# A change to a kernel

A Trainium2 kernel in raw Bass. Each change is traced through the code before it is run; then its result is given, and at the end why.

## The inputs

The reference program's inputs, by name, type and shape:

~~~text
x: float32 [3125, 256]
src: int32 [50000]
dst: int32 [50000]
edge_weight: float32 [50000]
L0_gnn_fc_w: float32 [3, 256, 256]
L0_gnn_fc_b: float32 [3, 256]
L0_gnn_ch_w: float32 [3, 4, 64, 64]
L0_gnn_ch_b: float32 [3, 4, 64]
L0_gnn_mlp_w: float32 [256, 768]
L0_gnn_mlp_b: float32 [256]
L1_gnn_theta_w: float32 [256, 256]
L1_gnn_theta_b: float32 [256]
L1_gnn_phi_w: float32 [256, 256]
L1_gnn_phi_b: float32 [256]
L2_gnn_W: float32 [256, 256]
L2_gnn_a_left: float32 [8, 32]
L2_gnn_a_right: float32 [8, 32]
L3_gnn_thetas: float32 [3, 256, 256]
L3_gnn_phis: float32 [3, 256, 256]
L3_gnn_gammas: float32 [3, 256]
L3_gnn_betas: float32 [3, 256]
~~~

## The kernel

This version passes the check below. Parts that the changes do not touch are left out, as marked.

~~~python
import concourse.bass as bass
from concourse import mybir
from contextlib import ExitStack, contextmanager
F32 = mybir.dt.float32
BF16 = mybir.dt.bfloat16
F16 = mybir.dt.float16
I32 = mybir.dt.int32
ALU = mybir.AluOpType
ACT = mybir.ActivationFunctionType
AX = mybir.AxisListType
ds = bass.ds
P = 128
N = 3125
E = 50000
D = 256
NT = (N + P - 1) // P
NP = NT * P
LAST = N - (NT - 1) * P
GT = 4
NG = -(-E // (P * GT))
SETS = 6
DEEP = 2 * SETS
ET = NG * GT
EP = ET * P
CHAIN = ET
# ... lines 26 to 28 left out
HEADS = 8
TW = D + HEADS
RW = D + 2 * HEADS
# ... lines 32 to 36 left out
LAYERS = 3
# ... lines 38 to 42 left out
        self.eng, self.sem, self.n, self.turn, self.per, self.at = eng, sem, 0, 0, 0, 0
# ... lines 44 to 61 left out
        self.turn, self.per, self.n = 0, 0, start + turns * per
# ... lines 63 to 80 left out
        self.sem, self.before = sem, 0
# ... lines 82 to 85 left out
class Stage:
# ... lines 87 to 89 left out
    def sem(self, name):
        self.sems.append(self.stack.enter_context(self.nc.semaphore(f"{self.name}_{name}")))
        return self.sems[-1]
# ... lines 93 to 96 left out
        before, Stage.used = Stage.used, sorted(s.num for s in self.sems)
# ... lines 98 to 109 left out
def build(nc, a, out):
    top = ExitStack()
    Stage.used = []
    with top:
# ... lines 114 to 118 left out
        def carve(base, *wanted):
            at, made = 0, []
            for shape, dt in wanted:
                n = 1
                for k in shape:
                    n *= k
                words = n if dt in (F32, I32) else -(-n // 2)
                v = base[:, at:at + words]
                if dt != F32:
                    v = v.bitcast(dt)
                names = "abcd"[:len(shape)]
                if len(shape) > 1:
                    v = v.rearrange(f"p ({' '.join(names)}) -> p {' '.join(names)}", **dict(zip(names, shape)))
                made.append(v)
                at += words
            assert at <= base.shape[1], (at, base.shape)
            return made
        X = sb("X", [P, NT, D])
        ARENA = sb("ARENA", [P, NT * 3 * RW])
        AGW_BASE = ARENA[:, 0:NT * RW]
        AGW = AGW_BASE.rearrange("p (t d) -> p t d", d=RW)
        AGG = AGW[:, :, 0:D]
        C = ARENA[:, NT * RW:NT * 2 * RW].rearrange("p (t d) -> p t d", d=RW)
        YBASE = ARENA[:, NT * 2 * RW:NT * 3 * RW]
# ... lines 143 to 153 left out
        HB = 14
# ... lines 155 to 163 left out
        NST, LOWE = sb("NST", [P, ET]), sb("LOWE", [P, ET])
# ... lines 165 to 170 left out
        before = sb("before", [P, P])
# ... lines 172 to 174 left out
        GW = sb("GW", [P, LAYERS, 2, D])
        GB = sb("GB", [P, LAYERS, D])
        TURNED = sb("TURNED", [P, (3 * LAYERS + 3) * 2 * D])
        MW, TH1, DF1, W2, TH3, DF3 = carve(TURNED, ((LAYERS, 2, D), F32), *[((2, D), F32)] * 3, *[((LAYERS, 2, D), F32)] * 2)
# ... lines 179 to 183 left out
        SRCI, BYSRC = sb("SRCI", [P, ET], I32), sb("BYSRC", [P, ET], I32)
# ... lines 185 to 214 left out
        def setup():
            whole, part = E // CHAIN, E % CHAIN
# ... lines 217 to 227 left out
            steps = ET // HB
            half = steps // 2
            u = NODE_UNROLL
            with Stage(nc, "set") as st:
# ... lines 232 to 234 left out
                (zeroed, filled, prev_in, padded, blank, src_in, dst_in, w_in, gcn_in, x_in, rest_in, cast_dst,
                 hot_sem, made, held, summed, wide, gw_made, gw_moved, chain,
                 spread_sem, picked, rooted, masks, xturned, xt, product, scaled, done, stored, row_stored) = (st.sem(n) for n in names)
# ... lines 238 to 242 left out
                def _(eng):
# ... lines 244 to 261 left out
                    eng.memset(misc[0:1, 0:RW], 0.0).then_inc(zeroed, 1)
                    eng.memset(low_sent, LOW).then_inc(zeroed, 1)
                    eng.wait_ge(zeroed, 8)
                    eng.memset(sent[0:1, D + HEADS:RW], LOW).then_inc(zeroed, 1)
# ... lines 266 to 271 left out
                def _(eng):
                    def edges(columns, flat, sem):
                        eng.dma_start(columns[0:whole, :], flat[0:whole * CHAIN].rearrange("(p t) -> p t", t=CHAIN)).then_inc(sem, 16)
                        eng.dma_start(columns[whole:whole + 1, 0:part], flat[whole * CHAIN:E].rearrange("(o t) -> o t", o=1)).then_inc(sem, 16)
# ... lines 276 to 309 left out
                    for k in range(NT // u):
                        eng.wait_ge(done, (k + 1) * u)
                        eng.dma_start(T[k * u * P:(k + 1) * u * P, :].rearrange("(t p) d -> p t d", p=P),
                                      AGG[:, k * u:(k + 1) * u, :]).then_inc(stored, 16)
# ... lines 314 to 318 left out
                def _(eng):
# ... lines 320 to 359 left out
                    def multiply(t, slot, _):
                        eng.wait_ge(xt, t + 1)
                        if t < 4:
                            eng.wait_ge(held, steps + 2)
                            eng.wait_ge(gw_moved, 2 * LAYERS)
                        else:
                            eng.wait_ge(scaled, t - 3)
                        for k in range(2):
                            last = eng.matmul(wide_ps[:, t % 4, 0:D], XT[:, slot, k * P:(k + 1) * P], GW[:, 0, k, :],
                                              start=k == 0, stop=k == 1)
                        last.then_inc(product, 1)
                    pipelined(NT, u, eng, (turn, 2), (multiply, 0), flat=True)
                @block.vector
                def _(eng):
                    c = Count(eng, chain)
                    eng.memset(SRCI[pads, part:ET], N).then_inc(padded, 1)
                    eng.memset(dst_i[pads, part:ET], N).then_inc(padded, 1)
                    eng.memset(WE[pads, part:ET], 0.0).then_inc(padded, 1)
# ... lines 378 to 406 left out
                    eng.wait_ge(summed, steps + 1)
# ... lines 408 to 437 left out
                def _(eng):
                    eng.wait_ge(dst_in, 32)
                    eng.wait_ge(padded, 4)
                    eng.activation(DSTF[:, :], dst_i, ACT.Copy).then_inc(cast_dst, 1)
                    eng.sem_inc(held, 2)
                    def hold(first, turns):
                        with eng.Fori(0, turns) as i:
                            for b in range(2):
                                n = i * 2 + (first + b)
                                eng.wait_ge(made, n + 3)
                                eng.activation(HIST[0:HI, ds(n * HB, HB), :],
                                               wide_ps[0:HI, b, 0:HB * LO].rearrange("p (k l) -> p k l", l=LO), ACT.Copy).then_inc(held, 1)
                    hold(0, half // 2)
                    for l in range(LAYERS):
                        eng.wait_ge(gw_made, 2 * l + 1)
                        eng.activation(GW[:, l], wide_ps[:, 2, :].rearrange("p (k d) -> p k d", k=2), ACT.Copy).then_inc(gw_moved, 1)
                        eng.wait_ge(gw_made, 2 * l + 2)
                        eng.activation(GB[:, l, :], wide_ps[:, 3, 0:D], ACT.Copy).then_inc(gw_moved, 1)
# ... lines 456 to 458 left out
                    def take(t, slot, _):
# ... lines 460 to 462 left out
                        eng.activation(XT[:, slot, :], cols[:, t % 3, 0:D], ACT.Copy).then_inc(xt, 1)
                    def scale(t, slot, _):
# ... lines 465 to 469 left out
                        eng.activation(TMP[:, slot, :], wide_ps[:, t % 4, 0:D], ACT.Copy, scale=norm_out[:, t:t + 1]).then_inc(scaled, 1)
# ... lines 471 to 504 left out
        def mark(eng, first, flag, marked):
            for t in range(NT):
                eng.indirect_dma_start(flag, bass.IndirectOffsetOnAxis(ap=first[:, t:t + 1], axis=0),
                                       ones[:, 0:1], None, bounds_check=EP - 1, oob_is_err=False).then_inc(marked.sem, 16)
        def numbers_and_weights_beside(st, name):
            names = ("dhot", "dmade", "raw_in", "ph3_in", "ready", "wmade", "wmoved", "chain", "summed", "above", "spread",
                     "picked", "rooted", "over", "reached")
            (dhot, dmade, raw_in, ph3_in, ready, wmade, wmoved, chain, summed, above, spread_sem,
             picked, rooted, over, reached) = (st.sem(f"side_{n}") for n in names)
# ... lines 514 to 525 left out
            steps = NT // u
# ... lines 527 to 556 left out
            def on_vector(eng):
# ... lines 558 to 573 left out
                def chains(n, w, i):
# ... lines 575 to 585 left out
                    if i == steps:
                        eng.wait_ge(over, done + steps)
# ... lines 588 to 598 left out
                    if i == steps + 2:
                        eng.wait_ge(over, done + steps + 1)
# ... lines 601 to 653 left out
            def on_tensor(eng):
                def extras(g, q, turn):
# ... lines 656 to 670 left out
                    if chain_step(g) is not None:
# ... lines 672 to 680 left out
                        if i == steps + 1:
                            eng.wait_ge(reached, done + steps + 1)
# ... lines 683 to 696 left out
            def on_scalar(eng):
                def extras(g, q, turn):
                    j = turn_of(g - 1)
                    if j is not None:
                        eng.wait_ge(wmade, j + 1)
                        eng.activation(turns[j][1], wp[:, :].rearrange("p (k d) -> p k d", k=2), ACT.Copy).then_inc(wmoved, 1)
# ... lines 703 to 707 left out
        RANKS = ET // RB // 2
        def rank_beside(layer):
            first = (layer - 1) * RANKS
            steps = RANKS
            def beside(st, name):
                names = ("hot", "flipped", "taken", "met", "passed", "ranked")
                hot, flipped, taken, met, passed, ranked = (st.sem(n) for n in names)
# ... lines 715 to 718 left out
                def at(phase, fn):
# ... lines 720 to 723 left out
                def on_vector(eng):
                    eng.sem_inc(ranked, 2)
                    def one_hots(k, b):
# ... lines 727 to 729 left out
                    def places(k, b):
# ... lines 731 to 739 left out
                        eng.tensor_tensor(pos[:, ds((k + first) * RB, RB)], rank[:, 1, :], rank[:, 0, :], ALU.subtract).then_inc(ranked, 1)
# ... lines 741 to 761 left out
                def on_scalar(eng):
                    eng.sem_inc(taken, 1)
                    def take(k, b):
# ... lines 765 to 768 left out
                        eng.activation(rank_tf[0:HI, b, :], turned_hot[0:HI, 0, :], ACT.Copy).then_inc(taken, 1)
# ... lines 770 to 772 left out
        def order_beside(st, name):
            payload, placed, opened, summed, digits_chain = (st.sem(n) for n in ("payload", "placed", "opened", "summed", "digits"))
# ... lines 775 to 781 left out
            def on_vector(eng):
# ... lines 783 to 788 left out
                def one_hots(g, q, turn):
# ... lines 790 to 839 left out
        def node_products(name, stage, w1, out1, w2=None, out2=None, gather=None, table=None, table2=None, scatter=None, marks=None,
# ... lines 841 to 843 left out
            with Stage(nc, name) as st:
                names = ("staged", "turned", "xt", "made", "moved", "done", "chain", "passed", "stored", "selected", "crossed", "mended",
                         "ends_turned", "carried")
                staged, turned, xt, made, moved, done, chain, passed, stored, selected, crossed, mended, ends_turned, carried = (st.sem(n) for n in names)
                got = gathered[0:NT // u]
                if norm is not None:
                    added, aggregated, rooted, factors, apart = (
                        st.sem(n) for n in ("added", "aggregated", "rooted", "factors", "apart"))
# ... lines 852 to 857 left out
                if gather is not None or scatter is not None or marks is not None:
                    @block.gpsimd
                    def _(eng):
                        if gather is not None:
                            rows, index = gather
                            for t in range(NT):
                                got[t % u].arrived(eng, t // u)
                                eng.indirect_dma_start(AGG[:, t, :], None, rows,
                                                       bass.IndirectOffsetOnAxis(ap=index[:, t:t + 1], axis=0)).then_inc(got[t % u].sem, 16)
                        if marks is not None:
                            mark(eng, *marks, scatter_sem)
                        if scatter is not None:
                            source, rows, index = scatter
                            for t in range(NT):
                                eng.wait_ge(done, u + t + 1)
                                eng.indirect_dma_start(rows, bass.IndirectOffsetOnAxis(ap=index[:, t:t + 1], axis=0),
                                                       source[:, t, :], None, bounds_check=EP - 1, oob_is_err=False).then_inc(scatter_sem.sem, 16)
# ... lines 875 to 877 left out
                def _(eng):
# ... lines 879 to 917 left out
                    def ahead(t, slot, turn):
                        if gather is not None:
                            got[slot].arrived(eng, turn + 1)
                            eng.wait_ge(crossed, t + (u + 1))
                            eng.tensor_tensor(tile_of(AGG, t), xps[:, t % 2, 0:D], tile_of(AGG, t), ALU.add).then_inc(mended, 1)
# ... lines 923 to 974 left out
                def _(eng):
                    eng.sem_inc(xt, u)
                    if crossing:
                        eng.wait_ge(ends_turned, 2)
                        eng.activation(CARRY, mps[:, 1, 0:D], ACT.Copy).then_inc(carried, 1)
                    def ahead(t, slot, _):
                        eng.wait_ge(turned, t + (u + 1))
                        eng.wait_ge(made_free, t + 1)
                        eng.activation(C[:, t, 0:D] if keep_turned else XT[:, slot, :], tps[:, t % 2, 0:D], ACT.Copy).then_inc(xt, 1)
# ... lines 984 to 992 left out
                    def keep(t, slot, _):
                        eng.wait_ge(factors, t * 2 + 2)
                        eng.activation(tile_of(X, t), tile_of(X, t), ACT.Identity,
                                       bias=shift[:, slot:slot + 1], scale=factor[:, slot:slot + 1]).then_inc(staged, 1)
# ... lines 997 to 1017 left out
        def stage_gcn(layer):
            def stage(eng, t, slot, chain, staged):
                eng.scalar_tensor_tensor(TMP2[:, slot, :], tile_of(AGG, t), norm_in[:, ds(t, 1)], CHB[:, layer, :],
# ... lines 1021 to 1024 left out
        def gcn_table(layer):
            def out1(eng, t, slot, ps):
                return eng.activation(TMP[:, slot, :], ps, ACT.Copy, scale=norm_out[:, ds(t, 1)])
            def out2(eng, t, slot, ps, done):
                eng.tensor_tensor(tile_of(X, t), ps[:, D:2 * D], tile_of(X, t), ALU.add)
                eng.scalar_tensor_tensor(tile_of(AGG, t), GB[:, layer, :], norm_out[:, ds(t, 1)], TMP[:, slot, :],
                                         ALU.mult, ALU.add).then_inc(done, 1)
            return out1, out2
        def nothing_beside(st, name):
            return {}
        def edge_pass(name, index, ops, mask, weighted, beside=nothing_beside, picks=()):
            op0, op1 = ops
            sets = SETS if weighted or picks else DEEP
            U = 2 * sets
            more, = carve(AGW_BASE, ((SETS * GT, D), F32))
            def slot(g, k):
                at = g % sets * GT + k
# ... lines 1042 to 1048 stand in the diff
                got = gathered[0:sets]
                stored = [st.sem(f"stored{b}") for b in range(OB // 2)]
                moved, linked = (st.sem(n) for n in ("moved", "linked"))
                if weighted:
# ... lines 1053 to 1058 stand in the diff
                flat = side.get("flat", True)
                def beside_on(engine, eng):
                    return side[engine](eng) if engine in side else ([], [])
                block = st.block()
                @block.sync
                def _(eng):
                    def store(g, q, turn):
                        if g % 2:
                            eng.wait_ge(linked, g * GT + (GT + 8))
                            pair = O[:, g % OB - 1:g % OB + 1, :, :].rearrange("p g k d -> p (g k) d")
                            eng.dma_start(PRC[:, (g - 1) * GT:(g + 1) * GT, :], pair).then_inc(stored[g % OB // 2], 16)
                    early, late = beside_on("sync", eng)
                    pipelined(NG, U, eng, *early, (store, 0), *late, flat=flat)
                    for b in range(OB // 2):
                        eng.wait_ge(stored[b], 16 * -(-(NG // 2 - b) // (OB // 2)))
                @block.gpsimd
                def _(eng):
                    for g in range(NG):
                        q = g % sets
                        if g >= sets and weighted:
# ... lines 1079 to 1081 left out
                        for k in range(GT - (g in pick_of)):
                            t = g * GT + k
                            eng.indirect_dma_start(slot(g, k), None, T,
                                                   bass.IndirectOffsetOnAxis(ap=index[:, t:t + 1], axis=0)).then_inc(got[q].sem, 16)
                @block.tensor
                def _(eng):
                    def spread_nodes(i):
                        if i < len(picks):
                            eng.wait_ge(laid, i + 1)
                            if i >= 2:
                                eng.wait_ge(hots, (i - 1) * BITS)
                            eng.matmul(rows_ps[:, i % 2, 0:P], ones[:, :], diag[:, i % 2, :], start=True, stop=True).then_inc(spread, 1)
                    def pick(g, q, turn):
                        if g not in pick_of:
                            return
# ... lines 1097 to 1102 stand in the diff
                        for c in range(BITS):
# ... lines 1104 to 1110 stand in the diff
                    if steps:
                        pipelined(NG, U, eng, *steps, flat=flat)
                    if "tensor_end" in side:
                        side["tensor_end"](eng)
                @block.scalar
                def _(eng):
                    def move(g, q, turn):
                        got[g % sets].arrived(eng, dmas(g))
                        for h in range(2):
                            eng.wait_ge(linked, g * GT + (2 * h + 2))
                            bank = mv[:, 2 * (q % 2) + h, :]
                            for k in range(2):
# ... lines 1123 to 1130 stand in the diff
                def _(eng):
                    eng.sem_inc(linked, 8)
                    def link(g, q, turn):
                        for k in range(GT):
                            if k == 0 and g >= OB and g % 2 == 0:
                                eng.wait_ge(stored[g % OB // 2], g // OB * 16)
                            if not weighted:
                                if k == 0:
                                    got[g % sets].arrived(eng, dmas(g))
                                here = slot(g, k)
                                if k == GT - 1 and g in pick_of:
                                    eng.wait_ge(used, (pick_of[g] + 1) * BITS)
                                    here = made_ps[:, pick_of[g] % 4, 0:D]
# ... lines 1144 to 1153 left out
                    def lay_out(g, q, turn):
                        if g in pick_of:
# ... lines 1156 to 1158 left out
                            eng.tensor_scalar(diag[:, i % 2, :], ident[:, :], node_of[:, g:g + 1], None, ALU.mult).then_inc(laid, 1)
                    def one_hots(g, q, turn):
                        if g in pick_of:
                            i = pick_of[g]
                            eng.wait_ge(spread, i + 1)
                            for c in range(BITS):
                                if i >= 2:
                                    eng.wait_ge(used, (i - 2) * BITS + c + 1)
                                at = slice(c * CH, (c + 1) * CH)
                                eng.tensor_tensor(hot_rows[:, i % 2, at, :], rows_ps[:, i % 2, 0:P].unsqueeze(1).broadcast_to([P, CH, P]),
                                                  key[:, at].unsqueeze(2).broadcast_to([P, CH, P]), ALU.is_equal).then_inc(hots, 1)
                    if picks:
# ... lines 1171 to 1177 stand in the diff
                        side["vector_end"](eng)
            for q in range(sets):
                got[q].close(dmas(NG - 1 - (NG - 1 - q) % sets))
        CT = C[:, :, 0:D].rearrange("p t (k n) -> p t k n", k=2)
        BNS, BMV, BF = sb("BNS", [P, 2, 7, 6]), sb("BMV", [P, 2, 2]), sb("BF", [P, 2, 2])
        def batch_norm(name, layer, gather, w1=None, table=None, out_rows=None):
            u = NODE_UNROLL
            SELS, CARRY, HALVES = carve(GBASE, ((u, P), F32), ((D,), F32), ((2, P), F32))
            with Stage(nc, name) as st:
                names = ("chain", "selected", "crossed", "mended", "ends_turned", "carried", "turned", "evicted", "rooted", "normed",
                         "made", "moved", "stored", "spread", "rooted_rows", "scaled_rows", "done")
                (chain, selected, crossed, mended, ends_turned, carried, turned, evicted, rooted, normed,
                 made, moved, stored, spread, rooted_rows, scaled_rows, done) = (st.sem(n) for n in names)
# ... lines 1191 to 1195 left out
                def _(eng):
                    rows, index = gather
                    for t in range(NT):
                        got[t % u].arrived(eng, t // u)
                        eng.indirect_dma_start(AGG[:, t, :], None, rows,
                                               bass.IndirectOffsetOnAxis(ap=index[:, t:t + 1], axis=0)).then_inc(got[t % u].sem, 16)
                @block.tensor
                def _(eng):
# ... lines 1204 to 1212 left out
                    def turn(t):
# ... lines 1214 to 1217 left out
                        for k in range(2):
                            at = slice(k * P, (k + 1) * P)
                            eng.matmul(tps[:, t % 2, at], AGG[0:n, t, at], ident[0:n, :], start=True, stop=False)
                            last = eng.matmul(tps[:, t % 2, at], C[0:n, t, at], ident[0:n, :], start=False, stop=True)
# ... lines 1222 to 1239 left out
                def _(eng):
                    eng.wait_ge(ends_turned, 2)
                    eng.activation(CARRY, ps[:, 1, 0:D], ACT.Copy).then_inc(carried, 1)
# ... lines 1243 to 1248 left out
                    for c in range(NT // u):
                        for k in range(2):
                            tiles = CT[:, c * u:(c + 1) * u, k, :]
                            eng.activation(tiles, tiles, ACT.Relu, bias=BF[:, k, 1:2], scale=BF[:, k, 0:1]).then_inc(normed, 1)
                    if w1 is None:
                        for c in range(NT // u):
                            at = slice(c * u, (c + 1) * u)
                            eng.wait_ge(spread, c + 1)
                            eng.activation(RST[:, at], RST[:, at], ACT.Sqrt).then_inc(rooted_rows, 1)
                            eng.wait_ge(scaled_rows, c + 1)
                            for t in range(c * u, (c + 1) * u):
                                eng.activation(X[:, t, :], X[:, t, :], ACT.Identity, bias=NMR[:, t:t + 1], scale=RST[:, t:t + 1]).then_inc(done, 1)
                @block.vector
                def _(eng):
# ... lines 1263 to 1295 left out
                    c.link(eng.tensor_tensor(BF[:, :, 1], BETT[:, 2 * layer:2 * layer + 2], BF[:, :, 1], ALU.subtract))
                    eng.sem_inc(rooted, 1)
                    if w1 is not None:
                        for t in range(NT):
                            eng.wait_ge(made, t + 1)
                            eng.tensor_copy(AGG[:, t, :], ps[:, t % 4, 0:D]).then_inc(moved, 1)
                        return
                    def rows_of(k):
# ... lines 1304 to 1313 left out
                        at = slice(k * u, (k + 1) * u)
                        c.link(eng.tensor_scalar(RST[:, at], MV[:, at, 1], EPS, None, ALU.add))
                        eng.sem_inc(spread, 1)
                    def factors_of(k):
                        at = slice(k * u, (k + 1) * u)
                        eng.wait_ge(rooted_rows, k + 1)
                        c.link(eng.reciprocal(RST[:, at], RST[:, at]))
                        c.link(eng.scalar_tensor_tensor(NMR[:, at], MV[:, at, 0], -1.0, RST[:, at], ALU.mult, ALU.mult))
# ... lines 1322 to 1328 left out
                def _(eng):
                    for k in range(NT // u):
                        if w1 is not None:
                            eng.wait_ge(moved, (k + 1) * u)
                            eng.dma_start(table[k * u * P:(k + 1) * u * P, :].rearrange("(t p) d -> p t d", p=P),
                                          AGG[:, k * u:(k + 1) * u, :]).then_inc(stored, 16)
# ... lines 1335 to 1341 left out
            for g in got:
                g.close(u)
        def all_beside(*parts):
            def beside(st, name):
                sides = [part(st, name) for part in parts]
                def steps_on(engine):
                    def steps(eng):
                        lists = [side[engine](eng) for side in sides if engine in side]
                        return [x for early, _ in lists for x in early], [x for _, late in lists for x in late]
                    return steps
                ends = {k: side[k] for side in sides for k in side if k.endswith("_end")}
                return dict({engine: steps_on(engine) for engine in ("vector", "tensor", "scalar", "sync")}, **ends)
            return beside
        def own_term_beside(w, bias=None):
            def beside(st, name):
                made, moved = st.sem("own_made"), st.sem("own_moved")
                own = st.stack.enter_context(nc.psum_tensor(f"{name}_own", [P, 2, 512], F32))
                def on_tensor(eng):
                    def multiply(g, q, turn):
                        if g < NT:
                            if g >= 2:
                                eng.wait_ge(moved, g - 1)
                            for k in range(2):
                                last = eng.matmul(own[:, g % 2, 0:D], CT[:, g, k, :], w[:, k, :], start=k == 0, stop=k == 1 and bias is None)
                            if bias is not None:
                                last = eng.matmul(own[:, g % 2, 0:D], ones[0:1, :], bias[0:1, :], start=False, stop=True)
                            last.then_inc(made, 1)
                    return [], [(multiply, 0)]
                def on_scalar(eng):
                    def move(g, q, turn):
                        if g < NT:
                            eng.wait_ge(made, g + 1)
                            eng.activation(C[:, g, 0:D], own[:, g % 2, 0:D], ACT.Copy).then_inc(moved, 1)
                    return [], [(move, 0)]
                return dict(tensor=on_tensor, scalar=on_scalar)
            return beside
        def copy_to(dst):
            def out1(eng, t, slot, ps):
                return eng.activation(tile_of(dst, t), ps, ACT.Copy)
            return out1
        def flow_l0():
            for l in range(LAYERS):
                edge_pass(f"e{l}", SRCI, (ALU.mult, ALU.add), NST, True, rank_beside(l) if l else numbers_and_weights_beside)
                if l < LAYERS - 1:
                    out1, out2 = gcn_table(l + 1)
                    node_products(f"n{l + 1}", stage_gcn(l), GW[:, l + 1], out1, MW[:, l], out2,
                                  gather=(PR, end_sum), table=(AGG, T), crossing=0)
                else:
                    def out1(eng, t, slot, ps):
                        return eng.activation(TMP[:, slot, :], ps, ACT.Copy)
# ... lines 1392 to 1394 left out
        def flow_l1():
            def add_bias(eng, t):
                return eng.tensor_tensor(tile_of(X, t), tile_of(X, t), MB[:, :], ALU.add)
            node_products("n4", None, DF1, copy_to(AGG), table=(AGG, T), norm=(add_bias,), marks=(first_src, flag_src),
                          keep_turned=True)
            edge_pass("e3", SRCI, (ALU.add, ALU.max), LOWE, False, all_beside(order_beside, own_term_beside(TH1, B1)))
        def attention_pass():
            W1, W2_ = BT + 1, BT + 2
            raw = YBASE[:, 0:ET * HEADS]
            HW = HEADS * W2_
            ER, WL, WM, EM, run, zed, lrelu, score, prob, DEN, low_by, same_by, scaled_row, first_i, er_first = carve(
                AGW_BASE, ((ET + 2, HEADS), F32), ((NB, W2_), F32), ((NB, W2_), F32), ((2, 2, HW), F32), ((HW,), F32),
# ... lines 1407 to 1411 left out
            with Stage(nc, "att") as st:
                got = gathered[0:SETS]
                stored = [st.sem(f"stored{b}") for b in range(OB)]
                names = ("raw_in", "first", "er_in", "flags_in", "masks", "packed", "chain", "scored", "expd", "dens", "rowed", "weighed", "linked",
                         "dens_in", "rescaled", "made")
                (raw_in, first, er_in, flags_in, masks, packed, chain, scored, expd, dens, rowed, weighed, linked,
                 dens_in, rescaled, made) = (st.sem(n) for n in names)
# ... lines 1419 to 1422 left out
                def _(eng):
                    eng.dma_start(raw, ERE.rearrange("(p c) h -> p (c h)", p=P)).then_inc(raw_in, 16)
                    eng.wait_ge(masks, 1)
                    eng.dma_start(LOWE[:, :], flag_src.rearrange("(p c) o -> p (c o)", p=P)).then_inc(flags_in, 16)
# ... lines 1427 to 1432 left out
                    for k in range(OB):
                        eng.wait_ge(stored[k], 16 * -(-(NG - k) // OB))
                @block.gpsimd
                def _(eng):
                    eng.wait_ge(first, 1)
                    eng.indirect_dma_start(er_first, None, ERT, bass.IndirectOffsetOnAxis(ap=first_i, axis=0)).then_inc(er_in, 16)
                    for g in range(NG):
# ... lines 1440 to 1442 left out
                        for k in range(GT):
                            t = g * GT + k
                            eng.indirect_dma_start(G[:, q * GT + k, :], None, T2,
                                                   bass.IndirectOffsetOnAxis(ap=SRCI[:, t:t + 1], axis=0)).then_inc(got[q].sem, 16)
                @block.scalar
                def _(eng):
                    def pack(b, q, turn):
# ... lines 1450 to 1454 left out
                        for window, by in ((WL, low_by[:, q % 2, 0:HW]), (WM, same_by[:, q % 2, :])):
                            eng.activation(heads(by), window[:, ds(b, 1), :].broadcast_to([P, HEADS, W2_]), ACT.Copy)
# ... lines 1457 to 1460 left out
                        eng.activation(heads(EM[:, q % 2, 0])[:, :, 1:W1], rows.rearrange("p t h -> p h t"), ACT.Copy).then_inc(packed, 1)
# ... lines 1462 to 1469 left out
                    def rows_of_block(b, q, turn):
# ... lines 1471 to 1475 left out
                        eng.activation(OA[:, q % 2, :, TW:RW], heads(EM[:, q % 2, 1])[:, :, 1:W1].rearrange("p h t -> p t h"), ACT.Copy).then_inc(rowed, 1)
                    pipelined(NB, U, eng, (pack, 1), (exps, 1), (rows_of_block, 0), flat=True)
                @block.vector
                def _(eng):
# ... lines 1480 to 1500 left out
                    def soft(b, q, turn):
# ... lines 1502 to 1522 left out
                        eng.tensor_tensor(score[:, i], lrelu[:, 0], lrelu[:, 1], ALU.subtract).then_inc(scored, 1)
# ... lines 1524 to 1575 left out
        def attention_nodes(w1, table):
            u = NODE_UNROLL
            ONE = 4 * u
            with Stage(nc, "comb") as st:
# ... lines 1580 to 1582 left out
                (chain, expd, scored, turned, back, maxed, weights, weighted, selected, crossed, filled,
                 weighed, pooled, spread, rooted_rows, scaled_rows, staged, xturned, xt, made, moved, moved_last,
                 stored) = (st.sem(n) for n in names)
# ... lines 1586 to 1605 left out
                def _(eng):
                    for t in range(NT):
                        got = gathered[t // u]
                        eng.indirect_dma_start(YW[:, t, :], None, PA, bass.IndirectOffsetOnAxis(ap=end_sum[:, t:t + 1], axis=0)).then_inc(got.sem, 16)
# ... lines 1610 to 1615 left out
                def _(eng):
                    eng.transpose(t8[H8, 0:P], ENDS_A[:, TW:RW], ident[:, :]).then_inc(turned, 1)
                    eng.wait_ge(maxed, 2)
                    eng.transpose(tk, S8[H8, 1, :], ident[H8, H8]).then_inc(back, 1)
                    eng.wait_ge(weighted, 3)
                    for t in range(NT):
# ... lines 1622 to 1625 left out
                        eng.matmul(across[:, t % 3, TW:RW], SELS[:, t % RING, 1, :], ends[:, TW:RW], start=True, stop=True).then_inc(crossed, 1)
# ... lines 1627 to 1644 left out
                def _(eng):
                    eng.wait_ge(weights, 1)
                    eng.activation(zc[:, 3], zc[:, 2], ACT.Exp).then_inc(weights, 1)
                    for t in range(NT):
                        eng.wait_ge(crossed, t + 1)
                        eng.activation(AGW[:, t, 0:TW], across[:, t % 3, 0:TW], ACT.Copy).then_inc(filled, 1)
                        eng.activation(AGW[:, t, TW:RW], across[:, t % 3, TW:RW], ACT.Identity, bias=ALONE[:, 0, t:t + 1]).then_inc(filled, 1)
# ... lines 1652 to 1657 left out
                    def evict(t):
                        eng.wait_ge(made, t + 1)
                        eng.activation(AGG[:, t, :], mps[:, t % 2, 0:D], ACT.Copy).then_inc(moved, 1)
                    square_roots(0)
                    square_roots(1)
                    for k in range(NT // u):
                        eng.wait_ge(scaled_rows, k + 1)
                        for t in range(k * u, (k + 1) * u):
                            eng.activation(X[:, t, :], X[:, t, :], ACT.Identity, bias=NMR[:, t:t + 1], scale=RST[:, t:t + 1]).then_inc(staged, 1)
                        for t in range(k * u, (k + 1) * u):
                            eng.wait_ge(xturned, t + 1)
                            eng.activation(C[:, t, 0:D], tps[:, t % 2, 0:D], ACT.Copy).then_inc(xt, 1)
# ... lines 1670 to 1674 left out
                def _(eng):
# ... lines 1676 to 1687 left out
                    eng.tensor_tensor(ends[:, 0:D].rearrange("p (h d) -> p h d", h=HEADS), ENDS_A[:, 0:D].rearrange("p (h d) -> p h d", h=HEADS),
                                      zc[:, 3].unsqueeze(2).broadcast_to([P, HEADS, D // HEADS]), ALU.mult).then_inc(weighted, 1)
                    eng.tensor_tensor(ends[:, D:TW], ENDS_A[:, D:TW], zc[:, 3], ALU.mult).then_inc(weighted, 1)
                    eng.tensor_copy(ends[:, TW:RW], tk).then_inc(weighted, 1)
# ... lines 1692 to 1696 left out
                    def scores(k):
# ... lines 1698 to 1707 left out
                        c.link(eng.tensor_tensor(z_[:, :, T], l_[:, :, T], top_[:, T].unsqueeze(1).broadcast_to([P, 3, u, HEADS]), ALU.subtract))
# ... lines 1709 to 1760 left out
                    for t in range(ONE, NT):
                        eng.wait_ge(made, t + 1)
                        eng.tensor_copy(AGG[:, t, :], mps[:, t % 2, 0:D]).then_inc(moved_last, 1)
                @block.sync
                def _(eng):
                    for k in range(NT // u):
# ... lines 1767 to 1770 left out
                        eng.dma_start(table[k * u * P:(k + 1) * u * P, :].rearrange("(t p) d -> p t d", p=P),
                                      AGG[:, k * u:(k + 1) * u, :]).then_inc(stored, 16)
                    eng.wait_ge(stored, NT // u * 16)
            for k in range(NT // u):
                gathered[k].close(u)
        def flow_l2():
            def out2(eng, t, slot, ps, done):
                eng.tensor_copy(tile_of(C[:, :, D:RW], t), ps[:, D:D + 2 * HEADS]).then_inc(done, 1)
            def own_term(eng, t):
                return eng.tensor_tensor(tile_of(AGG, t), tile_of(C[:, :, 0:D], t), tile_of(AGG, t), ALU.add)
            def positive(eng, t):
                return eng.scalar_tensor_tensor(tile_of(X, t), tile_of(AGG, t), 0.0, tile_of(X, t), ALU.max, ALU.add)
            node_products("n5", None, W2, copy_to(C[:, :, 0:D]), WA, out2, table=(C[:, :, 0:TW], T2), table2=(C[:, :, TW:RW], ERT),
# ... lines 1784 to 1790 stand in the diff
                if l < LAYERS - 1:
                    batch_norm(f"bn{l}", l, (PR, end_src), w1=TH3[:, l + 1], table=T)
                else:
                    batch_norm(f"bn{l}", l, (PR, end_src), out_rows=out)
        setup()
        flow_l0()
        flow_l1()
        flow_l2()
        flow_l3()
INPUTS = ["x", "src", "dst", "edge_weight",
          "L0_gnn_fc_w", "L0_gnn_fc_b", "L0_gnn_ch_w", "L0_gnn_ch_b", "L0_gnn_mlp_w", "L0_gnn_mlp_b",
          "L1_gnn_theta_w", "L1_gnn_theta_b", "L1_gnn_phi_w", "L1_gnn_phi_b",
          "L2_gnn_W", "L2_gnn_a_left", "L2_gnn_a_right",
# ... lines 1804 to 1818 left out
~~~

## The check

Each version is built for the chip and then run in the instruction-level simulator with its race detector on. The run must end, and the outputs must be finite and agree with the reference within bounds. A version can fail by a data race, a semaphore race, a deadlock, NaN or inf, wrong values, a read of memory that it has not written, or a refusal by the build. The simulator fills memory that was never written with NaN and refuses most reads of bytes that still belong to an earlier tile. The race detector takes semaphore waits and drains, with what follows from them, as order. Queue order serves between TensorE's matmuls and transposes, except in the row-tile case below; on another engine it does not order a compute instruction's write after an earlier compute instruction's read, whatever the distance. It also counts as data races, when nothing orders them, two engines on one PSUM bank and 32-partition quadrant, reads included; two matmuls from different row tiles of one tiling mode into one bank and quadrant; and two Pool instructions in which different Q7 cores both read or both write the same 16 partitions, the cores being counted from each operand's start partition. A wait on an engine's compute instruction covers its earlier compute instructions. Most reads of SBUF or PSUM bytes last written under another tensor's name are refused, padding included.

## Change 1, to the kernel above

~~~diff
--- before.py
+++ after.py
@@ -1042,7 +1042,12 @@
                 return G[:, at, 0:D] if at < SETS * GT else more[:, at - SETS * GT, :]
             pick_of = {g: i for i, g in enumerate(picks)}
             CH, BITS = 5, NT // 5
-            hot_rows, diag, node_of, key = carve(YBASE, ((2, NT, P), F32), ((2, P), F32), ((NG,), F32), ((NT,), F32))
+            high, hot_rows, diag, node_of, key = carve(YBASE, ((NT, D), BF16), ((2, NT, P), BF16), ((2, P), F32), ((NG,), F32), ((NT,), F32))
+            SPLIT, RES = 3, GW[:, :, :, :].rearrange("p l k d -> p (l k) d")
+            def split_tiles(g):
+                return range(g * SPLIT, min((g + 1) * SPLIT, NT))
+            def lower(j):
+                return AGW_BASE[:, j * RW:j * RW + D].bitcast(BF16).rearrange("p (k d) -> p k d", k=2)
             def dmas(g):
                 return sum(GT - (k in pick_of) for k in range(g % sets, g + 1, sets))
             with Stage(nc, name) as st:
@@ -1053,6 +1058,7 @@
                     mv = st.stack.enter_context(nc.psum_tensor(f"{name}_mv", [P, 4, 2 * D], F32))
                 if picks:
                     keyed, laid, spread, hots, used = (st.sem(n) for n in ("keyed", "laid", "spread", "hots", "used"))
+                    highs, rests, mids, lows = (st.sem(n) for n in ("highs", "rests", "mids", "lows"))
                     rows_ps = st.stack.enter_context(nc.psum_tensor(f"{name}_pr", [P, 2, 512], F32))
                     made_ps = st.stack.enter_context(nc.psum_tensor(f"{name}_pm", [P, 4, 512], F32))
                 side = beside(st, name)
@@ -1097,6 +1103,7 @@
                         i = pick_of[g]
                         if i == 0:
                             spread_nodes(0)
+                            eng.wait_ge(lows, NT)
                         spread_nodes(i + 1)
                         if i >= 4:
                             eng.wait_ge(linked, (picks[i - 4] + 1) * GT + 8)
@@ -1104,7 +1111,9 @@
                             eng.wait_ge(hots, i * BITS + c + 1)
                             for j in range(c * CH, (c + 1) * CH):
                                 n = P if j < NT - 1 else LAST
-                                last = eng.matmul(made_ps[:, i % 4, 0:D], hot_rows[0:n, i % 2, j, :], AGG[0:n, j, :], start=j == 0, stop=j == NT - 1)
+                                for k, part in enumerate((high[0:n, j, :], lower(j)[0:n, 0, :], lower(j)[0:n, 1, :])):
+                                    last = eng.matmul(made_ps[:, i % 4, 0:D], hot_rows[0:n, i % 2, j, :], part,
+                                                      start=j == 0 and k == 0, stop=j == NT - 1 and k == 2)
                             last.then_inc(used, 1)
                     early, late = beside_on("tensor", eng)
                     steps = [*early, *([(pick, 0)] if picks else []), *late]
@@ -1123,8 +1132,16 @@
                                 last = eng.activation(bank[:, k * D:(k + 1) * D], slot(g, 2 * h + k), ACT.Copy,
                                                       scale=WE[:, ds(g * GT + (2 * h + k), 1)])
                             last.then_inc(moved, 1)
+                    def take_high(g, q, turn):
+                        for j in split_tiles(g):
+                            eng.activation(high[:, j, :], AGG[:, j, :], ACT.Copy).then_inc(highs, 1)
+                    def take_middle(g, q, turn):
+                        for j in split_tiles(g):
+                            eng.wait_ge(rests, j + 1)
+                            eng.activation(lower(j)[:, 0, :], RES[:, j % (2 * SPLIT), :], ACT.Copy).then_inc(mids, 1)
                     early, late = beside_on("scalar", eng)
-                    steps = [*early, *([(move, 0)] if weighted else []), *late]
+                    splitting = [(take_high, 2), (take_middle, 1)] if picks else []
+                    steps = [*early, *splitting, *([(move, 0)] if weighted else []), *late]
                     if steps:
                         pipelined(NG, U, eng, *steps, flat=flat)
                 @block.vector
@@ -1171,7 +1188,17 @@
                         eng.tensor_copy(node_of[:, :], index.rearrange("p (g k) -> p g k", k=GT)[:, :, GT - 1]).then_inc(keyed, 1)
                         eng.tensor_scalar(key[:, :], iota_b[:, 0:NT], float(P), iota_p[:, 0:1], ALU.mult, ALU.add).then_inc(keyed, 1)
                         eng.wait_ge(keyed, 2)
-                    picking = [(lay_out, 7), (one_hots, 5)] if picks else []
+                    def take_rest(g, q, turn):
+                        for j in split_tiles(g):
+                            eng.wait_ge(highs, j + 1)
+                            if j >= 2 * SPLIT:
+                                eng.wait_ge(lows, j - 2 * SPLIT + 1)
+                            eng.tensor_tensor(RES[:, j % (2 * SPLIT), :], AGG[:, j, :], high[:, j, :], ALU.subtract).then_inc(rests, 1)
+                    def take_low(g, q, turn):
+                        for j in split_tiles(g):
+                            eng.wait_ge(mids, j + 1)
+                            eng.tensor_tensor(lower(j)[:, 1, :], RES[:, j % (2 * SPLIT), :], lower(j)[:, 0, :], ALU.subtract).then_inc(lows, 1)
+                    picking = [(take_rest, 1), (take_low, 0), (lay_out, 7), (one_hots, 5)] if picks else []
                     early, late = beside_on("vector", eng)
                     pipelined(NG, U, eng, *early, *picking, (link, 0), *late, flat=flat, head=0 if flat else U)
                     if "vector_end" in side:
@@ -1784,7 +1811,7 @@
                           scatter=(C[:, :, TW:RW], ERE, first_dst), gather=(PR, end_max), norm=(own_term, positive), crossing=1)
             attention_pass()
             attention_nodes(TH3[:, 0], T)
-        PICKS = [g for g in range(NG) if g * 28 // NG != (g - 1) * 28 // NG]
+        PICKS = [9 + i * 87 // 37 for i in range(38)]
         def flow_l3():
             for l in range(LAYERS):
                 edge_pass(f"e{5 + l}", BYSRC, (ALU.add, ALU.max), LOWE, False, own_term_beside(DF3[:, l]), picks=PICKS)
~~~

### Trace

1. The hunks, in order.
- Hunk 1: `high` (25×256 BF16) joins the YBASE carve and `hot_rows` becomes BF16. `RES` is a six-slot view of GW, and `lower(j)` is a BF16 view over AGG tile j.
- Hunk 2: new semaphores `highs`, `rests`, `mids`, `lows`.
- Hunk 3: the first pick on TensorE waits `lows` for NT.
- Hunk 4: three BF16 matmuls per tile replace one FP32 matmul into `made_ps`.
- Hunk 5: ScalarE gains `take_high` (2) and `take_middle` (1) before the beside steps.
- Hunk 6: VectorE gains `take_rest` (1) and `take_low` (0), beside `lay_out` (7) and `one_hots` (5).
- Hunk 7: PICKS becomes 38 groups, 9, 11, 13, ..., 96.

2. Space. NT = 25, RW = 272, so YBASE holds 6800 words. The new carve needs 3200 + 3200 + 256 + 98 + 25 = 6779 words. The old one needed 6400 + 256 + 98 + 25 = 6779 too. It fits. `RES` has 3·2 = 6 slots of 256 and is indexed by `j % 6`, in bounds.

3. Do the in-place writes destroy AGG too early? `lower(j)[:, 0, :]` covers words 0..127 of AGG tile j, and `[:, 1, :]` covers words 128..255. `take_middle` writes the first half after `eng.wait_ge(rests, j + 1)`. That increment follows the subtraction that read AGG[j], which itself waited on `highs`, the ScalarE read. `take_low` waits `mids` and writes the second half, from `RES` and `lower(j)[:, 0]` only. Both readers of AGG[j] have finished by then. A slot of `RES` is rewritten only after `eng.wait_ge(lows, j - 2 * SPLIT + 1)`, and that low has followed the middle's read. These reuses are ordered.

4. Is the old AGG content needed later in the pass? `more` also lies on AGW_BASE, but with picks `sets = SETS`, so `slot` stays in G. The following `batch_norm` gathers whole rows into `AGG[:, t, :]`. GW in flow_l3 has no printed reader after the GCN layers; some lines are left out, so nothing further is claimed.

5. Values and operands. Three BF16 parts hold 8 + 8 + 8 significant bits, and a one-hot is exact in BF16, so FP32 accumulation in PSUM loses little. `start` is set only at j = 0, k = 0 and `stop` at j = 24, k = 2, which makes one group per bank. Both matmul operands are BF16. VectorE takes FP32 and BF16 inputs in one instruction, and each new one reads SBUF only. These are legal on the printed lines.

6. Meaning of the step numbers. `pipelined` itself is left out. `lay_out` 7, `one_hots` 5 and `link` 0 must run in that order for one group, since each feeds the next through TensorE, so the number is a lead: step s runs fn(s + lead). `flat` is True because `own_term_beside` returns no "flat".

7. First trips of the split.
- ScalarE, step −2: `take_high(0)`, `highs` 3.
- VectorE, step −1: `take_rest(0)`, `rests` 3.
- ScalarE, step −1: `take_middle(0)`, `mids` 3.
- VectorE, step 0: `take_low(0)`, `lows` 3.

`split_tiles(8)` is tile 24 alone, so `lows` would reach 25 at VectorE step 8, one step before pick 9. Taken alone this chain closes.

8. Can VectorE reach step 8? At step 2, `lay_out(9)` raises `laid` to 1. At step 4, `lay_out(11)` raises it to 2, and `one_hots(9)` then executes `eng.wait_ge(spread, i + 1)` with i = 0, so it needs `spread` at 1. The only increment is in `spread_nodes`, which is called only inside `pick`. `spread_nodes(0)` is called under `if i == 0`, which now means g = 9. VectorE therefore waits at step 4 until TensorE arrives at step 9.

9. Can TensorE reach step 9 while VectorE stands at step 4? Its steps 0..8 contain `multiply(g)` from `own_term_beside(DF3[:, l])`, which has `eng.wait_ge(moved, g - 1)` for g ≥ 2. `multiply(8)` needs that `moved` at 7, which means the own-term `move(6)` on ScalarE.

10. Can ScalarE reach `move(6)`? Its list is `[*early, *splitting, ..., *late]`, so step s runs `take_high(s + 2)`, `take_middle(s + 1)`, `move(s)`. VectorE has run `take_rest` up to group 5, at its step 4, so `rests` = 18. ScalarE step 4 needs `take_middle(5)`, tiles 15..17, `rests` up to 18, which passes, and `move(4)` makes `moved` = 5. Step 5 needs `take_middle(6)`, tile 18, `eng.wait_ge(rests, 19)`. That increment belongs to `take_rest(6)` at VectorE step 5, behind the blocked `one_hots(9)`.

11. The state that results.
- VectorE: step 4, waiting `spread` ≥ 1.
- ScalarE: step 5, waiting `rests` ≥ 19.
- TensorE: `multiply(6)` passes on `moved` 5; `multiply(7)` waits `moved` ≥ 6.

TensorE waits on ScalarE, ScalarE on VectorE, VectorE on TensorE. Does order within a step rescue it? If `move(5)` ran before `take_middle(6)`, `moved` would be 6 and `multiply(7)` would pass. `multiply(8)` would still need 7, which is behind ScalarE step 5. The cycle stands in both orders.

12. Why the earlier picks escaped it: the old list starts at g = 0, since 0 differs from −28 // 98 = −1. TensorE then issued `spread_nodes(0)` and `spread_nodes(1)` at its step 0 with no multiply ahead, and ScalarE waited on no VectorE work. The later first pick and the new `rests` waits close the loop together.

13. Remaining place: `hot_rows` reuse still waits `(i - 2) * BITS + c + 1` on `used`, which still gets one increment per c, on the last of fifteen matmuls. That closes.

14. Weighing. Storage, reuse order and arithmetic hold on the printed lines. The three-engine cycle is fixed by queue order and counts, so it is met on every schedule, in the first picked pass, e5, before any picked row is produced. The forecast is a deadlock; the remaining doubt is the unprinted body of `pipelined`.

Verdict before the run: it deadlocks (chance of passing: 6 in 100).

### Result

The version deadlocked.

~~~text
DeadlockException: Deadlock detected!
simulate(): machine quiescent with 42 timeline(s) still parked — deadlock:
  core 0 I-31964: parked on SemWait { wait: SyncWait { sync_type: semaphore, id: 162, ant_name: Some("e5_linked"), wait_mode: sem_ge_imm, wait_value: Some(32), wait_reg: None }, receive_overhead_ns: 0 }
  core 0 I-32184: parked on SemWait { wait: SyncWait { sync_type: semaphore, id: 162, ant_name: Some("e5_linked"), wait_mode: sem_ge_imm, wait_value: Some(28), wait_reg: None }, receive_overhead_ns: 8 }
  core 0 I-33237: parked on SemWait { wait: SyncWait { sync_type: semaphore, id: 199, ant_name: Some("e5_own_moved"), wait_mode: sem_ge_imm, wait_value: Some(6), wait_reg: None }, receive_overhead_ns: 29 }
  core 0 I-36550: parked on SemWait { wait: SyncWait { sync_type: semaphore, id: 179, ant_name: Some("e5_rests"), wait_mode: sem_ge_imm, wait_value: Some(19), wait_reg: None }, receive_overhead_ns: 8 }
[cut]
~~~

## Trying a fix

Steps 8 to 11 found it: `e5_rests` 19 is ScalarE, `e5_own_moved` 6 is TensorE. The two `e5_linked` waits follow from stopped links; the message is cut. A repair must issue each spread five steps early, outside pick 9's `lows` wait, which would also withhold `spread_nodes(1)`.

~~~diff
--- before.py
+++ after.py
@@ -1099,11 +1099,11 @@
                             eng.matmul(rows_ps[:, i % 2, 0:P], ones[:, :], diag[:, i % 2, :], start=True, stop=True).then_inc(spread, 1)
                     def pick(g, q, turn):
+                        if g + 5 in pick_of:
+                            spread_nodes(pick_of[g + 5])
                         if g not in pick_of:
                             return
                         i = pick_of[g]
                         if i == 0:
-                            spread_nodes(0)
                             eng.wait_ge(lows, NT)
-                        spread_nodes(i + 1)
                         if i >= 4:
                             eng.wait_ge(linked, (picks[i - 4] + 1) * GT + 8)
~~~

Spreads for groups 9, 11 and 13 now issue at TensorE steps 4, 6 and 8, each before the `lows` wait. VectorE can reach step 8, where `take_low(8)` stands before `one_hots(13)`, which needs `used` from pick 9. All 38 spreads are still issued once, in order. The remaining risks are list order within a step of the unprinted `pipelined`, the left-out wait in `lay_out`, and a storage or value fault that the deadlock hid. Chance of passing: 77 in 100.

The patched version passed the check.

The run confirms that the cycle is gone and no further fault stops the check; the patched version was not run on a chip. It cures the fault and keeps the split and all 38 picks. "must issue each spread five steps early" is too strong: on the printed lines hoisting only the first two would do (not run). TensorE now meets the waits on `laid` and `hots` earlier, and the literal 5 copies the lead of `one_hots`, so a change of that lead calls for a fresh trace.

## Why change 1 failed

The deciding rule comes from the code: each engine's instructions stand in one queue, and the waits form a cycle. Before the change the first two spreads stood at the head of TensorE's queue, behind no wait on the split. A chip would hang too (not run): the Trainium skill's page on debugging hangs names unsatisfiable semaphore waits as a cause, and its tensor engine page makes ScalarE and VectorE strict FIFO.

The trace in hindsight. Steps 8 to 11 decided it, and they hold. Step 7 closes the split chain "taken alone", but steps 7 and 8 miss a second cycle: the `lows` wait of 25 precedes `spread_nodes(1)`, so with only the first spread moved, VectorE would stop in step 6 at `one_hots(11)` with `lows` at 21. The patched version issues both first spreads ahead of that wait; a version with only the first one moved was not run. Step 6 inferred the meaning of the leads, because `pipelined` is left out; the parked values fit that inference. The VectorE wait on `spread` is not among the printed message lines; it follows from the code, and the `e5_linked` waits of 28 and 32 fit a stop of VectorE before `link(4)`.

To carry over. When a pipelined step's first active group moves later, or a cross-engine handshake is added to its queues, list what each engine must finish before that group and follow the waits round. Check also that a bulk wait such as `eng.wait_ge(lows, NT)` does not precede an increment its own producer needs.
